# A change to a kernel

A Trainium2 kernel in raw Bass. Each change is traced through the code before it is run; then its result is given, and at the end why.

## The inputs

From the reference program:

~~~python
kernel_name = 'mk_seq_postln_d1_jaxref_r8_fb465f'
_drawn_inputs = setup_inputs
def setup_inputs(seed: int=0):
    np.random.seed(seed)
    _w = jnp.asarray
    def _L0_attn_setup():
        import jax, jax.numpy as jnp
        import numpy as np
        HEADS = 16
        DIM_HEAD = 64
        HEIGHT = 16
        KERNEL = 5
        DILATION = 1
        ALPHA = 32 ** 2
        def stable_softmax(t, axis=-1, alpha=ALPHA):
            t = t / alpha
            t = t - jax.lax.stop_gradient(jnp.max(t, axis=axis, keepdims=True))
            return jax.nn.softmax(t * alpha, axis=axis)
        key = jax.random.key(seed)
        ks = jax.random.split(key, 5)
        b, n, dim = (4, 4097, 128)
        inner = HEADS * DIM_HEAD
        x = jax.random.normal(ks[0], (b, n, dim), dtype=jnp.float32)
        w_qkv = jax.random.normal(ks[1], (dim, 3 * inner), dtype=jnp.float32) * dim ** (-0.5)
        w_out = jax.random.normal(ks[2], (inner, dim), dtype=jnp.float32) * inner ** (-0.5)
        b_out = jax.random.normal(ks[3], (dim,), dtype=jnp.float32) * 0.02
        w_th = jax.random.normal(ks[4], (HEADS, HEADS), dtype=jnp.float32) * HEADS ** (-0.5)
        return {'x': x, 'w_qkv': w_qkv, 'w_out': w_out, 'b_out': b_out, 'w_th': w_th}
    _L0_attn_in = _L0_attn_setup()
    def _L0_ffn_setup():
        import jax, jax.numpy as jnp
        import numpy as np
        EPS = 1e-08
        def _ternary_linear(x, w):
            alpha = jnp.mean(jnp.abs(w))
            w_t = jnp.sign(w) * (jnp.abs(w) > 0.5 * alpha).astype(w.dtype)
            w_q = w + jax.lax.stop_gradient(w_t - w)
            d = x.shape[-1]
            rms = jnp.sqrt(jnp.sum(x * x, axis=-1, keepdims=True)) / jnp.sqrt(jnp.asarray(d, x.dtype))
            x_norm = x / (rms + EPS)
            return jnp.einsum('bsd,fd->bsf', x_norm, w_q)
        key = jax.random.key(seed)
        k1, k2, k3 = jax.random.split(key, 3)
        d_model, d_ff = (128, 512)
        B, S = (4, 512)
        x = jax.random.normal(k1, (B, S, d_model), dtype=jnp.float32)
        w_up = jax.random.normal(k2, (d_ff, d_model), dtype=jnp.float32) * 0.02
        w_down = jax.random.normal(k3, (d_model, d_ff), dtype=jnp.float32) * 0.02
        return {'x': x, 'w_up': w_up, 'w_down': w_down}
    _L0_ffn_in = _L0_ffn_setup()
    _d = {'L0_attn_x': _L0_attn_in['x'], 'L0_attn_w_qkv': _L0_attn_in['w_qkv'], 'L0_attn_w_out': _L0_attn_in['w_out'], 'L0_attn_b_out': _L0_attn_in['b_out'], 'L0_attn_w_th': _L0_attn_in['w_th'], 'L0_ffn_w_up': _L0_ffn_in['w_up'], 'L0_ffn_w_down': _L0_ffn_in['w_down']}
    _x0 = _d['L0_attn_x']
    _d['L0_attn_x'] = jax.random.normal(jax.random.fold_in(jax.random.key(seed), 1), (2, 1024, 128), dtype=_x0.dtype)
    del _x0
    return _d
def setup_inputs(seed=0):
    import zlib
    import numpy as np
    out = dict(_drawn_inputs(seed))
    spreads = {}
    factors = {'L0_attn_b_out': 2.782}
    for name, (base, spread) in spreads.items():
        noise = np.random.default_rng([zlib.crc32(name.encode()), seed]).standard_normal(out[name].shape)
        drawn = base * np.exp(spread * noise) if base else spread * noise
        out[name] = jnp.asarray(drawn.astype(out[name].dtype))
    for name, factor in factors.items():
        out[name] = (out[name] * factor).astype(out[name].dtype)
    return out
~~~

## The kernel

This version passes the check below. Parts that the changes do not touch are left out, as marked.

~~~python
import concourse.bass as bass
from concourse import mybir
from contextlib import ExitStack
F32 = mybir.dt.float32
F32R = mybir.dt.float32r
BF16 = mybir.dt.bfloat16
ALU = mybir.AluOpType
ACT = mybir.ActivationFunctionType
AX = mybir.AxisListType
RADD = bass.bass_isa.ReduceOp.add
B, N, D = 2, 1024, 128
H, DH = 16, 64
INNER = H * DH
FF = 512
P = 128
BLK = 16
SEG = BLK + 1
WIN = 3 * SEG - 1
PITCH = 64
IL = 8
# ... lines 21 to 23 left out
CHUNK = 256
CBLK = CHUNK // BLK
CPAIR = CBLK // 2
STEP_BLK = 4
SLOTS = IBLK // STEP_BLK
TILES = 2 * STEP_BLK
# ... lines 30 to 32 left out
EPS_LN, EPS_RMS = 1e-5, 1e-8
TPI = ITER_TOK // P
CT = CHUNK // P
CHUNKS = B * N // CHUNK
STEPS = CHUNKS * 4
LAG = 2
O_LAG = 6
F_LAG = 10
NT = B * N // P
FT = FF // P
def attention_ffn(nc, x, w_qkv, w_out, b_out, w_th, w_up, w_down, out, pt_rows):
    ctx = ExitStack()
    with ctx:
        def sb(name, shape, dt=F32):
            return ctx.enter_context(nc.sbuf_tensor(name, shape, dt))
        def sem(name):
            return ctx.enter_context(nc.semaphore(name))
        ident = sb("ident", [P, P])
# ... lines 51 to 56 left out
        ones = sb("ones", [P, P])
# ... lines 58 to 60 left out
        exps = sb("exps", [P, 2, CT])
# ... lines 62 to 73 left out
        xw = [sb(f"xw{i}", [P, CPAIR, 2, P], F32R) for i in range(2)]
        raw = sb("raw", [P, CPAIR, P])
        xr = sb("xr", [P, CT, P])
        attnS = sb("attnS", [P, CHUNK])
        res = [sb(f"res{i}", [P, CT, P]) for i in range(2)]
        x1n = sb("x1n", [P, CT, P])
        x1Th = sb("x1Th", [P, CHUNK], F32R)
# ... lines 81 to 95 stand in the diff
            wT = pb("wT", [P, 24, P])
            w_sb = [pb(f"w_sb{i}", [P, INNER]) for i in range(2)]
            PT = pb("PT", [P, H, P])
            wo_p = pb("wo_p", [P, 8, IL, H])
            w_sb.append(pb("w_sb2", [P, INNER]))
            wo_sb = pb("wo_sb", [P, 8, P])
            R = pb("R", [P, H, P])
            w_ff = pb("w_ff", [P, 2, FF])
            tern = pb("tern", [P, 2, FF])
            xq = pb("xq", [P, NT, P])
        with ExitStack() as last:
# ... lines 107 to 112 stand in the diff
            CTh, CTl = [], []
            for i in range(2):
                CTh.append(ab(f"CTh{i}", [P, H, CHUNK], F32R))
                CTl.append(ab(f"CTl{i}", [P, H, CHUNK], F32R))
            AT = ab("AT", [P, 2, 512], F32R)
# ... lines 118 to 122 left out
        bank = [ctx.enter_context(nc.psum_tensor(f"bank{i}", [P, 512], F32)) for i in range(8)]
        S_BANK, F_BANK, Y_BANK, T_BANK, C_BANK, O_BANK = 0, 1, [2, 3], 4, [5, 6], 7
# ... lines 125 to 129 left out
        s_fill, s_eva, s_evd = map(sem, ("s_fill", "s_evac_act", "s_evac_dve"))
# ... lines 131 to 134 left out
        s_raw, s_xwh, s_xwl, s_ones = map(sem, ("s_raw", "s_xw_high", "s_xw_low", "s_ones"))
        s_Y, s_Ye = sem("s_Y"), sem("s_Ye")
        s_S, s_max, s_sub, s_exp, s_sum, s_rec, s_norm = map(sem, (
            "s_S", "s_max", "s_sub", "s_exp", "s_sum", "s_rec", "s_norm"))
        s_T, s_ATh, s_ATl = map(sem, ("s_T", "s_ATh", "s_ATl"))
        s_C, s_CTh, s_CTl = map(sem, ("s_C", "s_CTh", "s_CTl"))
        s_O = sem("s_O")
        s_xr = sem("s_xr")
        f_stage, f_aT, f_res, f_st, f_var, f_vin, f_roots, f_rms, f_inv, f_rn, f_x1n, f_x1 = map(sem, (
            "f_stage", "f_aT", "f_res", "f_st", "f_var", "f_vin", "f_roots", "f_rms", "f_inv", "f_rn", "f_x1n", "f_x1"))
        f_xT, f_xTh, f_xTl, f_up, f_gelu, f_gh, f_gl, f_sq, f_sum = map(sem, (
            "f_xT", "f_xTh", "f_xTl", "f_up", "f_gelu", "f_gh", "f_gl", "f_sq", "f_sum"))
        f_dn, f_dS, f_back, f_hss, f_hroot, f_hden, f_hinv, f_y2, f_st2, f_agg2, f_var2, f_rstd2, f_out, f_store = map(sem, (
            "f_dn", "f_dS", "f_back", "f_hss", "f_hroot", "f_hden", "f_hinv", "f_y2", "f_st2", "f_agg2", "f_var2",
            "f_rstd2", "f_out", "f_store"))
        s_eps = sem("s_eps")
        FILLS = ([("x", 0, 0, "AD")]
                 + [("w", i, (2, 3, 4, 5)[i], "ADAD"[i]) for i in range(4)]
                 + [("g", i, (6, 7, 0, 1)[i], "AD") for i in range(4)])
        BETWEEN = [[("x", 1, 4, "AD"), ("w", 4, 5, "A")],
                   [("w", 5, 6, "D")],
                   [("p", 0, 7, "A"), ("p", 1, 1, "D")],
                   [("p", 2, 4, "A"), ("p", 3, 5, "D")]]
# ... lines 158 to 166 left out
        def read_no(who, kind, i):
            return sum(who in f[3] for f in ALLF[:fill_no(kind, i)])
# ... lines 169 to 177 left out
        def need(eng, semaphore, count):
            if count > 0:
                eng.wait_ge(semaphore, count)
# ... lines 181 to 188 left out
        def landed(c):
            return 16 * sum(pieces(*divmod(d, 2)) for d in range(c + 1))
        def row_parts(n):
            return 3 if n % 4 == 3 else 1
# ... lines 193 to 212 stand in the diff
            return Yb[chunk_par][:, :, IL * h0:IL * h0 + 2 * IL].rearrange("p t (h i) -> p h t i", i=IL)
# ... lines 214 to 221 stand in the diff
        @block.sync
        def _(sp):
            def x_load(b):
                t0 = b * (NT // B)
                sp.dma_start(xq[:, t0:t0 + TPI, :], x[b, 1:1 + ITER_TOK, :].rearrange("(m p) c -> p m c", p=P)).then_inc(s_xq[2 * b], 16)
                if b == 0:
                    sp.dma_start(w_sb[1][:, :], w_qkv[:, INNER:2 * INNER]).then_inc(s_wqkv[1], 16)
                sp.dma_start(xq[:, t0 + TPI:t0 + 7, :], x[b, 1 + ITER_TOK:897, :].rearrange("(m p) c -> p m c", p=P)).then_inc(s_xq[2 * b + 1], 16)
                sp.dma_start(xq[0:127, t0 + 7, :], x[b, 897:1024, :]).then_inc(s_xq[2 * b + 1], 16)
# ... lines 231 to 238 left out
            def window(I, par):
                b = I // 2
                for q in range(2):
                    for a in range(3):
                        s0 = 1 + (I % 2) * ITER_TOK + par * CHUNK + BLK * (q + a - 2)
                        own = slice(64 * q + SEG * a, 64 * q + SEG * a + BLK)
                        if s0 < 1:
                            sp.dma_start(raw[own, 0, :], zrow[0:BLK, :]).then_inc(s_raw, 16)
                            first, last = 1, CPAIR
# ... lines 248 to 258 left out
                    if I % 2 == 0 and par == 0:
                        row = 64 * q + BLK
# ... lines 261 to 270 left out
            flat = out.rearrange("b n c -> (b n) c")
            def residual_rows(n):
                need(sp, f_res, n)
                b, t0 = n // 4, 1 + n % 4 * CHUNK
                if n % 4 < 3:
                    sp.dma_start(xr[:, :, :], x[b, t0:t0 + CHUNK, :].rearrange("(m p) c -> p m c", p=P)).then_inc(s_xr, 16)
                else:
                    sp.dma_start(xr[:, 0, :], x[b, t0:t0 + P, :]).then_inc(s_xr, 16)
                    sp.dma_start(xr[0:P - 1, 1, :], x[b, t0 + P:N, :]).then_inc(s_xr, 16)
                    sp.dma_start(xr[P - 1:P, 1, :], x[b, 0:1, :]).then_inc(s_xr, 16)
            def store(n):
                sp.wait_ge(f_out, CT * (n + 1))
# ... lines 283 to 293 stand in the diff
            residual_rows(0)
            for c in range(1, CHUNKS):
                next_window(c)
# ... lines 297 to 300 left out
            store(CHUNKS - 5)
            residual_rows(CHUNKS - 2)
            store(CHUNKS - 4)
            residual_rows(CHUNKS - 1)
            for n in range(CHUNKS - 3, CHUNKS):
                store(n)
            sp.wait_ge(f_store, rows_done(CHUNKS - 1))
        @block.gpsimd
        def _(pool):
            nc.gpsimd.memset(ident[:, :], 0.0).then_inc(s_pool, 1)
            pool.wait_ge(s_pool, 1)
            nc.gpsimd.affine_select(out=ident[:, :], in_=ident[:, :], compare_op=ALU.not_equal, fill=1.0,
                                    base=0, pattern=[[-1, P]], channel_multiplier=1).then_inc(s_ident, 1)
            nc.gpsimd.memset(zrow[:, :], 0.0).then_inc(s_zero, 1)
            nc.gpsimd.memset(raw[:, :, :], 0.0).then_inc(s_raw0, 1)
            nc.gpsimd.memset(xT17[:, 0:3:2, 0:2, 0:BLK], 0.0).then_inc(s_zero, 1)
            nc.gpsimd.memset(sel[:, :], 0.0).then_inc(s_const, 1)
            nc.gpsimd.memset(ones[:, :], 1.0).then_inc(s_ones, 1)
# ... lines 319 to 348 left out
            tt = nc.gpsimd.tensor_tensor
# ... lines 350 to 353 left out
            def variance_roots(n):
                pool.wait_ge(f_vin, 2 * (n + 1))
                need(pool, f_x1, CT * n)
                tt(roots[:, :, :], var_in[:, :, :], exps[:, :, :], ALU.pow).then_inc(f_roots, 1)
            def hidden_low(n, t):
                pool.wait_ge(f_gh, 2 * n + t + 1)
                need(pool, f_dn, n)
                o = slice(2 * t, 2 * t + 2)
                tt(gTl[n == 6][:, o, :], gT[n == 6][:, o, :], f32(gTh[n == 6][:, o, :]), ALU.subtract).then_inc(f_gl, 1)
            def squares(n, t):
                pool.wait_ge(f_gl, 2 * n + t + 1)
                o = slice(2 * t, 2 * t + 2)
                tt(gT[n == 6][:, o, :], gT[n == 6][:, o, :], gT[n == 6][:, o, :], ALU.mult).then_inc(f_sq, 1)
                pool.wait_ge(f_sq, 2 * n + t + 1)
                tt(gT[n == 6][:, 2 * t, :], gT[n == 6][:, 2 * t, :], gT[n == 6][:, 2 * t + 1, :], ALU.add).then_inc(f_sum, 1)
            def hidden_root(n):
                pool.wait_ge(f_hss, n + 1)
# ... lines 371 to 414 stand in the diff
            copy = lambda o, i, **k: nc.scalar.activation(o, i, ACT.Copy, **k)
            act.dma_start(w_sb[0][:, :], w_qkv[:, 0:INNER]).then_inc(s_wqkv[0], 16)
            for b in range(B):
                act.dma_start(xq[127:128, (b + 1) * (NT // B) - 1, :], x[b, 0:1, :]).then_inc(s_xq[2 * b + 1], 16)
            act.dma_start(w_sb[2][:, :], w_qkv[:, 2 * INNER:3 * INNER]).then_inc(s_wqkv[2], 16)
            for b in range(B):
                act.dma_start(x0T[:, b:b + 1], x[b, 0, :].unsqueeze(1)).then_inc(s_x0T, 16)
# ... lines 422 to 443 left out
            for b in range(8):
                act.wait_ge(s_Y, b + 1)
                copy(Y_out(b, 0, 2 * b), bank[Y_BANK[b % 2]][:, :].rearrange("p (h t i) -> p h t i", h=2, i=IL)).then_inc(s_Ye, 1)
                if b % 2 == 1:
                    fills(BETWEEN[b // 2])
            def ct_hi(s):
                if s % 4 == 0:
# ... lines 451 to 457 stand in the diff
            def y_out(s, b):
                if s < STEPS - 4:
                    if s % 4 == 0 and b == 0:
                        need(act, s_S, s)
                    part = 8 + 2 * s + b
                    act.wait_ge(s_Y, part + 1)
                    copy(Y_out(b, part // 8 % 2, 2 * (part % 8)),
                         bank[Y_BANK[b]][:, :].rearrange("p (h t i) -> p h t i", h=2, i=IL)).then_inc(s_Ye, 1)
            def stage(n):
                act.wait_ge(s_O, n + 1)
                need(act, f_aT, n)
                add_bias = lambda o, i: nc.scalar.activation(o, i, ACT.Identity, bias=b_sb[:, 0:1])
                if n % 4 < 3:
                    add_bias(attnS[:, :], bank[O_BANK][:, 0:CHUNK]).then_inc(f_stage, 1)
                else:
                    add_bias(attnS[:, 0:CHUNK - 1], bank[O_BANK][:, 0:CHUNK - 1])
                    add_bias(attnS[:, CHUNK - 1:CHUNK], bosT[:, n // 4:n // 4 + 1]).then_inc(f_stage, 1)
            def x1_hi(n):
                act.wait_ge(f_xT, n + 1)
                need(act, f_up, 2 * n)
# ... lines 478 to 534 stand in the diff
            v = nc.vector
            dve.wait_ge(s_ident, 1)
            v.tensor_reduce(sel8[:, :], ident[:, :].rearrange("p (g k) -> p k g", k=IL), AX.X, ALU.add).then_inc(s_sel8, 1)
            def fills(fs):
                for kind, i, bk, who in fs:
# ... lines 540 to 595 left out
            for k in range(2):
                v.tensor_reduce(tsum[:, k:k + 1], w_ff[:, k, :], AX.X, ALU.add, apply_absolute_value=True).then_inc(s_asum, 1)
            def ternary():
# ... lines 599 to 601 left out
                for k in range(2):
                    v.scalar_tensor_tensor(out=w_ff[:, k, :], in0=w_ff[:, k, :], scalar=tsum[:, 4 + k:5 + k],
                                           in1=tern[:, k, :], op0=ALU.is_gt, op1=ALU.subtract).then_inc(s_tern, 1)
# ... lines 605 to 611 stand in the diff
                v.tensor_tensor(AT[:, 1, :], bank[T_BANK][:, :], f32(AT[:, 0, :]),
                                ALU.subtract).then_inc(s_ATl, 1)
            def shift(s):
                k = s % 2
                scores = bank[S_BANK][:, 0:TILES * WIN].rearrange("p (t w) -> p t w", w=WIN)
# ... lines 617 to 627 left out
            def residual(n):
# ... lines 629 to 642 left out
            def up_input(n):
                dve.wait_ge(f_roots, n + 1)
                for i in range(CT):
                    v.scalar_tensor_tensor(out=rms[:, i:i + 1], in0=roots[:, 1, i:i + 1], scalar=roots[:, 0, i:i + 1],
                                           in1=eps_rms[:, i:i + 1], op0=ALU.mult, op1=ALU.add).then_inc(f_rms, 1)
                dve.wait_ge(f_rms, CT * (n + 1))
                v.reciprocal(inv[:, :], rms[:, :]).then_inc(f_inv, 1)
                dve.wait_ge(f_inv, n + 1)
                v.tensor_tensor(rn[:, :], inv[:, :], roots[:, 0, :], ALU.mult).then_inc(f_rn, 1)
                dve.wait_ge(f_rn, n + 1)
                for i in range(CT):
                    v.tensor_scalar(x1n[:, i, :], res[n % 2][:, i, :], mv[:, i, 0:1], rn[:, i:i + 1], ALU.subtract,
                                    ALU.mult).then_inc(f_x1n, 1)
            def layernorm(n):
                for i in range(CT):
                    v.tensor_scalar(res[n % 2][:, i, :], res[n % 2][:, i, :], mv[:, i, 0:1], roots[:, 0, i:i + 1], ALU.subtract,
                                    ALU.mult).then_inc(f_x1, 1)
            def x1_lo(n):
                dve.wait_ge(f_xTh, n + 1)
                v.tensor_tensor(x1Tl[:, :], at_bank(n)[:, 0:CHUNK], f32(x1Th[:, :]), ALU.subtract).then_inc(f_xTl, 1)
            def hidden_high(n, t):
                dve.wait_ge(f_gelu, 2 * n + t + 1)
                need(dve, f_dn, n)
                o = slice(2 * t, 2 * t + 2)
                v.tensor_copy(gTh[n == 6][:, o, :], gT[n == 6][:, o, :]).then_inc(f_gh, 1)
            def hidden_low(n, t):
                dve.wait_ge(f_gh, 2 * n + t + 1)
                need(dve, f_dn, n)
                o = slice(2 * t, 2 * t + 2)
                v.tensor_tensor(gTl[n == 6][:, o, :], gT[n == 6][:, o, :], f32(gTh[n == 6][:, o, :]), ALU.subtract).then_inc(f_gl, 1)
            def hidden_sum(n):
                dve.wait_ge(f_back, n + 1)
                need(dve, f_hroot, n)
                v.tensor_scalar(hss[:, :], dn_bank(n)[:, CHUNK:CHUNK + CT], 1.0 / FF, None, ALU.mult).then_inc(f_hss, 1)
            def second(n):
                dve.wait_ge(f_hroot, n + 1)
                v.tensor_scalar(hden[:, :], hroot[:, :], EPS_RMS, None, ALU.add).then_inc(f_hden, 1)
                dve.wait_ge(f_hden, n + 1)
# ... lines 681 to 768 stand in the diff
            mm = nc.tensor.matmul
            def split3(o, wh, wl, rh, rl, start=True, stop=True, **k):
                mm(o, wh, rh, start=start, stop=False, **k)
                mm(o, wh, rl, start=False, stop=False, **k)
                return mm(o, wl, rh, start=False, stop=stop, **k)
            def y_part(bk, chunk_cols, h0):
                for n in range(2):
                    ins = split3(bank[Y_BANK[bk]][:, CHUNK * n:CHUNK * (n + 1)], Gh[:, h0 + n, :], Gl[:, h0 + n, :],
                                 xTh[:, chunk_cols], xTl[:, chunk_cols])
                ins.then_inc(s_Y, 1)
            def fills(fs):
                for kind, i, bk, who in fs:
# ... lines 781 to 785 left out
                    if kind == "x":
# ... lines 787 to 789 left out
                        for k in range(4):
                            ins = nc.tensor.transpose(bnk[:, P * k:P * k + P], xq[:, 4 * i + k, :], ident[:, :])
# ... lines 792 to 859 left out
            def transposes(s):
                pe.wait_ge(s_norm, s + 1)
                need(pe, s_ATl, s)
                for r in range(2):
                    for f in range(2):
                        o = bank[T_BANK][:, 256 * r:256 * r + 256].rearrange("p (h s) -> p h s", s=BLK)
                        k = 4 * r + 2 * f
                        ins = nc.tensor.transpose(o[:, :, IL * f:IL * f + IL],
                                                  E[s % 2][:, k:k + 2, :].rearrange("p t w -> p (t w)"), ident[:, :])
                ins.then_inc(s_T, 1)
            def scores(s):
# ... lines 871 to 882 left out
                if s % (2 * SLOTS) == 0:
                    ins = mm(bank[S_BANK][:, 0:TILES * WIN], sel[:, :], mask[:, :], start=False, stop=True, skip_group_check=True)
                else:
                    late = slice(2 * SEG - 1, WIN)
                    ins = mm(bank[S_BANK][:, 0:TILES * WIN].rearrange("p (t w) -> p t w", w=WIN)[:, :, late], sel[:, :],
                             mask[:, :].rearrange("p (t w) -> p t w", w=WIN)[:, :, late],
                             start=False, stop=True, skip_group_check=True)
# ... lines 890 to 896 stand in the diff
                    m, col = 2 * (s % 4) + r, slice(256 * r, 256 * r + 256)
                    for n, (a, c) in enumerate(((0, 0), (1, 0), (0, 1))):
# ... lines 899 to 905 stand in the diff
            def o_part(n, p):
                if p == 0:
                    pe.wait_ge(s_CTl, 8 * (n + 1))
                    need(pe, f_stage, n)
                for h in range(4 * p, 4 * p + 4):
                    ins = split3(bank[O_BANK][:, 0:CHUNK], Mh[:, h, :], Ml[:, h, :], CTh[n % 2][:, h, :], CTl[n % 2][:, h, :],
                                 start=(h == 0), stop=(h == H - 1))
                if p == 3:
# ... lines 914 to 920 stand in the diff
                ins.then_inc(f_aT, 1)
            def x1_T(n):
                pe.wait_ge(f_x1n, CT * (n + 1))
                for i in range(CT):
                    ins = nc.tensor.transpose(at_bank(n)[:, P * i:P * i + P], x1n[:, i, :], ident[:, :])
                ins.then_inc(f_xT, 1)
            def up(n, t):
                pe.wait_ge(f_xTl, n + 1)
                need(pe, f_gelu, 2 * n + (t if n < 5 else 0))
                for f in range(2):
                    o = up_bank(n, t)[:, CHUNK * f:CHUNK * f + CHUNK]
                    w = wuT[:, P * (2 * t + f):P * (2 * t + f) + P]
                    mm(o, w, x1Th[:, :], start=True, stop=False)
# ... lines 934 to 977 stand in the diff
                    pe.wait_ge(s_eva, read_no("A", "m", 3))
                    pe.wait_ge(s_evd, read_no("D", "m", 3))
                if s == F_LAG:
# ... lines 981 to 1021 stand in the diff
    import concourse.bacc as bacc
    from concourse.bass_utils import run_bass_kernel_spmd
    nc = bacc.Bacc("TRN2", target_bir_lowering=False, num_devices=1)
    arrays, args = {}, []
    for name in _INS:
        a = np.ascontiguousarray(inputs[name])
        arrays[f"in_{name}"] = a
        args.append(nc.dram_tensor(f"in_{name}", a.shape, mybir.dt.from_np(a.dtype), kind="ExternalInput").ap())
# ... lines 1030 to 1034 left out
~~~

## The check

Each version is built for the chip and then run in the instruction-level simulator with its race detector on. The run must end, and the outputs must be finite and agree with the reference within bounds. A version can fail by a data race, a semaphore race, a deadlock, NaN or inf, wrong values, a read of memory that it has not written, or a refusal by the build. The simulator fills memory that was never written with NaN and refuses most reads of bytes that still belong to an earlier tile.

## Change 1, to the kernel above

~~~diff
--- before.py
+++ after.py
@@ -81,15 +81,16 @@
         x1Tl = sb("x1Tl", [P, CHUNK], F32R)
         gT, gTh, gTl = [sb("gT", [P, FT, CHUNK])], [sb("gTh", [P, FT, CHUNK], F32R)], [sb("gTl", [P, FT, CHUNK], F32R)]
         dS = sb("dS", [P, CHUNK])
-        y2 = sb("y2", [P, CT, P])
+        y2 = [sb(f"y2_{i}", [P, CT, P]) for i in range(2)]
         st = sb("st", [P, CT, 6])
         mv = sb("mv", [P, CT, 2])
         st2 = sb("st2", [P, CT, 6])
-        mv2 = sb("mv2", [P, CT, 2])
+        mv2 = [sb(f"mv2_{i}", [P, CT, 2]) for i in range(2)]
         var_in = sb("var_in", [P, 2, CT])
         roots = sb("roots", [P, 2, CT])
-        rms, inv, rn, hss, hroot, hden, hinv, var2, rstd2 = [sb(name, [P, CT]) for name in (
-            "rms", "inv", "rn", "hss", "hroot", "hden", "hinv", "var2", "rstd2")]
+        rms, inv, rn, hss, hroot, hden, hinv, var2 = [sb(name, [P, CT]) for name in (
+            "rms", "inv", "rn", "hss", "hroot", "hden", "hinv", "var2")]
+        rstd2 = [sb(f"rstd2_{i}", [P, CT]) for i in range(2)]
         with ExitStack() as prep:
             def pb(name, shape, dt=F32):
                 return prep.enter_context(nc.sbuf_tensor(name, shape, dt))
@@ -107,6 +108,7 @@
             gT.append(last.enter_context(nc.sbuf_tensor("gT6", [P, FT, CHUNK], F32)))
             gTh.append(last.enter_context(nc.sbuf_tensor("gTh6", [P, FT, CHUNK], F32R)))
             gTl.append(last.enter_context(nc.sbuf_tensor("gTl6", [P, FT, CHUNK], F32R)))
+            gsq = last.enter_context(nc.sbuf_tensor("gsq", [P, FT, CHUNK], F32))
         with ExitStack() as attention:
             def ab(name, shape, dt=F32):
                 return attention.enter_context(nc.sbuf_tensor(name, shape, dt))
@@ -193,20 +195,22 @@
         def rows_done(n):
             return 16 * sum(row_parts(m) for m in range(n + 1))
         def o_parts(s):
-            if s < 30:
+            if s < 26:
                 return [divmod(s - O_LAG, 4)] if s >= O_LAG else []
-            return [(6, 2 * (s - 30)), (6, 2 * (s - 30) + 1)]
+            return {26: [(5, 0), (5, 1)], 27: [(5, 2), (5, 3)], 30: [(6, 0), (6, 1)], 31: [(6, 2), (6, 3)]}.get(s, [])
         def ffn(s):
-            return divmod(s - F_LAG, 4) if s >= F_LAG else (-1, -1)
-        UP_BANK = {5: (1, 2), 6: (2, 3), 7: (5, 6)}
-        AT_BANK = {6: 0, 7: 4}
-        DN_BANK = {6: 0, 7: 4}
+            first = [F_LAG + 4 * n for n in range(5)] + [28]
+            return [(n, s - f) for n, f in enumerate(first) if 0 <= s - f < 6]
+        UP_BANK = {5: (2, 3), 6: (0, 1), 7: (5, 6)}
+        AT_BANK = {5: 2, 6: 3, 7: 4}
         def up_bank(n, t):
             return bank[UP_BANK.get(n, (F_BANK, F_BANK))[t]]
         def at_bank(n):
             return bank[AT_BANK.get(n, F_BANK)]
         def dn_bank(n):
-            return bank[DN_BANK.get(n, F_BANK)]
+            return at_bank(n)
+        def c_bank(s, q):
+            return bank[q if s == 30 else C_BANK[q]]
         def heads(i):
             return [8 * (i // 2) + i % 2 + 2 * k for k in range(4)]
         def Y_out(b, chunk_par, h0):
@@ -214,8 +218,8 @@
         def ct_view(buf, sc, q):
             v = buf[:, :, :].rearrange("p h (r q s) -> p h r q s", q=2, s=BLK)
             return v[:, :, 2 * sc:2 * sc + 2, q, :].rearrange("p h r s -> p r h s")
-        def c_view(bk):
-            return bank[C_BANK[bk]][:, :].rearrange("p (r h s) -> p r h s", r=2, s=BLK)
+        def c_view(s, q):
+            return c_bank(s, q)[:, :].rearrange("p (r h s) -> p r h s", r=2, s=BLK)
         def f32(ap):
             return ap.bitcast(F32)
         block = ctx.enter_context(nc.Block())
@@ -283,11 +287,11 @@
                 r0 = n // 4 * N
                 t0 = r0 + 1 + n % 4 * CHUNK
                 if n % 4 < 3:
-                    sp.dma_start(flat[t0:t0 + CHUNK, :].rearrange("(m p) c -> p m c", p=P), y2[:, :, :]).then_inc(f_store, 16)
+                    sp.dma_start(flat[t0:t0 + CHUNK, :].rearrange("(m p) c -> p m c", p=P), y2[n % 2][:, :, :]).then_inc(f_store, 16)
                 else:
-                    sp.dma_start(flat[t0:t0 + P, :], y2[:, 0, :]).then_inc(f_store, 16)
-                    sp.dma_start(flat[t0 + P:r0 + N, :], y2[0:P - 1, 1, :]).then_inc(f_store, 16)
-                    sp.dma_start(flat[r0:r0 + 1, :], y2[P - 1:P, 1, :]).then_inc(f_store, 16)
+                    sp.dma_start(flat[t0:t0 + P, :], y2[n % 2][:, 0, :]).then_inc(f_store, 16)
+                    sp.dma_start(flat[t0 + P:r0 + N, :], y2[n % 2][0:P - 1, 1, :]).then_inc(f_store, 16)
+                    sp.dma_start(flat[r0:r0 + 1, :], y2[n % 2][P - 1:P, 1, :]).then_inc(f_store, 16)
             def next_window(c):
                 sp.wait_ge(s_xwl, c)
                 window(*divmod(c, 2))
@@ -371,44 +375,35 @@
                 tt(hroot[:, :], hss[:, :], exps[:, 1, :], ALU.pow).then_inc(f_hroot, 1)
             def last_root(n):
                 pool.wait_ge(f_var2, n + 1)
-                need(pool, f_out, CT * n)
-                tt(rstd2[:, :], var2[:, :], exps[:, 0, :], ALU.pow).then_inc(f_rstd2, 1)
+                need(pool, f_out, CT * (n - 1))
+                tt(rstd2[n % 2][:, :], var2[:, :], exps[:, 0, :], ALU.pow).then_inc(f_rstd2, 1)
             for s in range(STEPS):
-                n, k = ffn(s)
-                if k == 0 and n > 0:
-                    hidden_root(n - 1)
-                    last_root(n - 1)
-                if k == 3:
-                    hidden_low(n, 0)
-                    squares(n, 0)
-                    hidden_low(n, 1)
+                for n, k in ffn(s):
+                    if k == 4:
+                        hidden_root(n)
+                        last_root(n)
+                    if k == 3:
+                        hidden_low(n, 0)
+                        squares(n, 0)
+                        hidden_low(n, 1)
                 normalise(s)
-                if k == 3:
-                    squares(n, 1)
-                if k == 0:
-                    variance_roots(n)
+                for n, k in ffn(s):
+                    if k == 3:
+                        squares(n, 1)
+                    if k == 0:
+                        variance_roots(n)
                 c = (s + 2) // 4
                 if s % 4 == 2 and c < CHUNKS:
                     rows_high(c)
                 if s % 4 == 3 and (s + 1) // 4 < CHUNKS:
                     rows_low((s + 1) // 4)
-            hidden_low(5, 0)
             variance_roots(6)
-            hidden_low(5, 1)
-            squares(5, 0)
-            squares(5, 1)
             hidden_root(5)
-            hidden_low(6, 0)
-            hidden_low(6, 1)
             last_root(5)
-            squares(6, 0)
-            squares(6, 1)
+            variance_roots(7)
             hidden_root(6)
-            variance_roots(7)
+            hidden_root(7)
             last_root(6)
-            squares(7, 0)
-            squares(7, 1)
-            hidden_root(7)
             last_root(7)
         @block.scalar
         def _(act):
@@ -451,7 +446,7 @@
                     need(act, s_O, s // 4 - 1)
                 for q in range(2):
                     act.wait_ge(s_C, 2 * s + 1 + q)
-                    copy(ct_view(CTh[s // 4 % 2], s % 4, q), c_view(q)).then_inc(s_CTh, 1)
+                    copy(ct_view(CTh[s // 4 % 2], s % 4, q), c_view(s, q)).then_inc(s_CTh, 1)
             def at_hi(s):
                 act.wait_ge(s_T, s + 1)
                 copy(AT[:, 0, :], bank[T_BANK][:, :]).then_inc(s_ATh, 1)
@@ -478,57 +473,74 @@
                 copy(x1Th[:, :], at_bank(n)[:, 0:CHUNK]).then_inc(f_xTh, 1)
             def gelu(n, t):
                 act.wait_ge(f_up, 2 * n + t + 1)
-                need(act, f_back, n if n < 6 else n - 1)
+                need(act, f_back, {6: 0, 7: 6}.get(n, n))
                 nc.scalar.activation(gT[n == 6][:, 2 * t:2 * t + 2, :], up_bank(n, t)[:, :].rearrange("p (f c) -> p f c", f=2),
                                      ACT.Gelu).then_inc(f_gelu, 1)
+            def hidden_high(n, t):
+                act.wait_ge(f_gelu, 2 * n + t + 1)
+                o = slice(2 * t, 2 * t + 2)
+                copy(gTh[n == 6][:, o, :], gT[n == 6][:, o, :]).then_inc(f_gh, 1)
+            def squares(n, t):
+                act.wait_ge(f_gelu, 2 * n + t + 1)
+                need(act, f_back, n)
+                o = slice(2 * t, 2 * t + 2)
+                nc.scalar.activation(gsq[:, o, :], gT[n == 6][:, o, :], ACT.Square).then_inc(f_sum, 1)
             def down_out(n):
                 act.wait_ge(f_dn, n + 1)
                 need(act, f_back, n)
                 copy(dS[:, :], dn_bank(n)[:, 0:CHUNK]).then_inc(f_dS, 1)
             act.wait_ge(s_small, 32)
             for s in range(STEPS):
-                n, k = ffn(s)
-                if k == 0:
-                    if n > 0:
-                        down_out(n - 1)
-                    stage(n)
-                if k == 2:
-                    x1_hi(n)
+                for n, k in ffn(s):
+                    if k == 4:
+                        down_out(n)
+                    if k == 0:
+                        stage(n)
+                    if k == 2:
+                        x1_hi(n)
                 if s == LAG + 1:
                     act.wait_ge(s_pt, 16)
                 if s > LAG:
                     ct_hi(s - LAG - 1)
                 if s >= LAG:
                     at_hi(s - LAG)
-                if k == 3:
-                    gelu(n, 1)
+                for n, k in ffn(s):
+                    if k == 3:
+                        gelu(n, 1)
                 y_out(s, 0)
+                if s % 4 == 3:
+                    y_out(s, 1)
                 e = E[s % 2][:, :, 0:WIN]
                 act.wait_ge(s_sub, s + 1)
                 nc.scalar.activation(e, e, ACT.Exp).then_inc(s_exp, 1)
-                y_out(s, 1)
+                if s % 4 < 3:
+                    y_out(s, 1)
                 if s < len(IN_STEP):
                     fills(IN_STEP[s])
-                if k == 2:
-                    gelu(n, 0)
-            x1_hi(5)
+                for n, k in ffn(s):
+                    if k == 2:
+                        gelu(n, 0)
+            at_hi(30)
+            ct_hi(29)
             stage(6)
-            ct_hi(29)
-            at_hi(30)
-            gelu(5, 0)
-            gelu(5, 1)
+            at_hi(31)
             ct_hi(30)
-            at_hi(31)
+            down_out(5)
+            ct_hi(31)
             x1_hi(6)
-            ct_hi(31)
-            down_out(5)
+            stage(7)
             gelu(6, 0)
+            hidden_high(6, 0)
             gelu(6, 1)
+            hidden_high(6, 1)
+            squares(6, 0)
+            squares(6, 1)
             down_out(6)
-            stage(7)
             x1_hi(7)
             gelu(7, 0)
             gelu(7, 1)
+            squares(7, 0)
+            squares(7, 1)
             down_out(7)
         @block.vector
         def _(dve):
@@ -605,7 +617,7 @@
             def ct_lo(s):
                 for q in range(2):
                     dve.wait_ge(s_CTh, 2 * s + 1 + q)
-                    v.tensor_tensor(ct_view(CTl[s // 4 % 2], s % 4, q), c_view(q),
+                    v.tensor_tensor(ct_view(CTl[s // 4 % 2], s % 4, q), c_view(s, q),
                                     ct_view(f32(CTh[s // 4 % 2][:, :, :]), s % 4, q), ALU.subtract).then_inc(s_CTl, 1)
             def at_lo(s):
                 dve.wait_ge(s_ATh, s + 1)
@@ -681,88 +693,88 @@
                 v.reciprocal(hinv[:, :], hden[:, :]).then_inc(f_hinv, 1)
                 dve.wait_ge(f_hinv, n + 1)
                 dve.wait_ge(f_x1, CT * (n + 1))
-                need(dve, f_store, rows_done(n - 1))
-                for i in range(CT):
-                    v.scalar_tensor_tensor(out=y2[:, i:i + 1, :], in0=dn_bank(n)[:, P * i:P * i + P].unsqueeze(1),
+                need(dve, f_store, rows_done(n - 2))
+                for i in range(CT):
+                    v.scalar_tensor_tensor(out=y2[n % 2][:, i:i + 1, :], in0=dn_bank(n)[:, P * i:P * i + P].unsqueeze(1),
                                            scalar=hinv[:, i:i + 1], in1=res[n % 2][:, i:i + 1, :],
                                            op0=ALU.mult, op1=ALU.add).then_inc(f_y2, 1)
                 for i in range(CT):
                     dve.wait_ge(f_y2, CT * n + 1 + i)
-                    v.bn_stats(st2[:, i, :], y2[:, i, :]).then_inc(f_st2, 1)
+                    v.bn_stats(st2[:, i, :], y2[n % 2][:, i, :]).then_inc(f_st2, 1)
                 dve.wait_ge(f_st2, CT * (n + 1))
                 for i in range(CT):
-                    v.bn_aggr(mv2[:, i, :], st2[:, i, :]).then_inc(f_agg2, 1)
+                    v.bn_aggr(mv2[n % 2][:, i, :], st2[:, i, :]).then_inc(f_agg2, 1)
                 dve.wait_ge(f_agg2, CT * (n + 1))
                 need(dve, f_rstd2, n)
-                v.tensor_scalar(var2[:, :], mv2[:, :, 1], EPS_LN, None, ALU.add).then_inc(f_var2, 1)
+                v.tensor_scalar(var2[:, :], mv2[n % 2][:, :, 1], EPS_LN, None, ALU.add).then_inc(f_var2, 1)
             def result(n):
                 dve.wait_ge(f_rstd2, n + 1)
                 for i in range(CT):
-                    v.tensor_scalar(y2[:, i, :], y2[:, i, :], mv2[:, i, 0:1], rstd2[:, i:i + 1], ALU.subtract,
+                    v.tensor_scalar(y2[n % 2][:, i, :], y2[n % 2][:, i, :], mv2[n % 2][:, i, 0:1], rstd2[n % 2][:, i:i + 1], ALU.subtract,
                                     ALU.mult).then_inc(f_out, 1)
             dve.wait_ge(s_eps, 1)
             for s in range(STEPS):
-                n, k = ffn(s)
-                if k == 1 and n > 0:
-                    result(n - 1)
-                if k == 2:
-                    x1_lo(n)
-                if k == 3:
-                    hidden_high(n, 0)
+                for n, k in ffn(s):
+                    if k == 5:
+                        result(n)
+                    if k == 2:
+                        x1_lo(n)
+                    if k == 3:
+                        hidden_high(n, 0)
                 if s == LAG + 1:
                     dve.wait_ge(s_pt, 16)
                 if s > LAG:
                     ct_lo(s - LAG - 1)
                 if s >= LAG:
                     at_lo(s - LAG)
-                if k == 0 and n > 0:
-                    hidden_sum(n - 1)
-                if k == 1:
-                    up_input(n)
-                if k == 3:
-                    hidden_high(n, 1)
+                for n, k in ffn(s):
+                    if k == 4:
+                        hidden_sum(n)
+                    if k == 1:
+                        up_input(n)
+                    if k == 3:
+                        hidden_high(n, 1)
                 shift(s)
-                if k == 0 and n > 0:
-                    second(n - 1)
+                for n, k in ffn(s):
+                    if k == 4:
+                        second(n)
                 total(s)
                 if s < len(IN_STEP):
                     fills(IN_STEP[s])
-                if s == 0:
+                if s == 1:
                     ternary()
-                if k == 0:
-                    residual(n)
-                if k == 1:
-                    layernorm(n)
-            x1_lo(5)
+                for n, k in ffn(s):
+                    if k == 0:
+                        residual(n)
+                    if k == 1:
+                        layernorm(n)
+            at_lo(30)
             ct_lo(29)
-            at_lo(30)
+            at_lo(31)
+            ct_lo(30)
+            ct_lo(31)
             residual(6)
-            hidden_high(5, 0)
-            hidden_high(5, 1)
+            hidden_sum(5)
             up_input(6)
-            ct_lo(30)
-            at_lo(31)
+            layernorm(6)
             x1_lo(6)
-            layernorm(6)
-            ct_lo(31)
-            hidden_sum(5)
             second(5)
-            hidden_high(6, 0)
-            hidden_high(6, 1)
+            residual(7)
+            hidden_low(6, 0)
+            hidden_low(6, 1)
             result(5)
+            up_input(7)
             hidden_sum(6)
-            second(6)
-            residual(7)
-            up_input(7)
             x1_lo(7)
             layernorm(7)
-            result(6)
             hidden_high(7, 0)
             hidden_low(7, 0)
             hidden_high(7, 1)
             hidden_low(7, 1)
+            second(6)
             hidden_sum(7)
             second(7)
+            result(6)
             result(7)
         @block.tensor
         def _(pe):
@@ -890,7 +902,10 @@
                 ins.then_inc(s_S, 1)
             def c_part(s):
                 pe.wait_ge(s_ATl, s + 1)
-                need(pe, s_CTl, 2 * s)
+                need(pe, s_CTl, 2 * s if s < 30 else 60)
+                if s == 30:
+                    pe.wait_ge(s_sub, STEPS)
+                    pe.wait_ge(f_y2, CT * 5)
                 if s % 4 == 0:
                     pe.wait_ge(s_xwl, s // 4 + 1)
                 for r in range(2):
@@ -899,7 +914,7 @@
                         ins = []
                         for q in range(2):
                             row = slice(64 * q, 64 * q + WIN)
-                            ins.append(mm(bank[C_BANK[q]][:, col], xw[s // 4 % 2][row, m, c, :], AT[row, a, col],
+                            ins.append(mm(c_bank(s, q)[:, col], xw[s // 4 % 2][row, m, c, :], AT[row, a, col],
                                           start=(n == 0), stop=(n == 2)))
                 for i in ins:
                     i.then_inc(s_C, 1)
@@ -914,7 +929,7 @@
                     ins.then_inc(s_O, 1)
             def attn_back(n):
                 pe.wait_ge(f_stage, n + 1)
-                if n < 6:
+                if n < 5:
                     need(pe, f_y2, CT * n)
                 for i in range(CT):
                     ins = nc.tensor.transpose(at_bank(n)[:, P * i:P * i + P], attnS[:, P * i:P * i + P], ident[:, :])
@@ -934,44 +949,53 @@
                     ins = mm(o, w, x1Tl[:, :], start=False, stop=True)
                 ins.then_inc(f_up, 1)
             def down(n):
-                if n < 5:
-                    pe.wait_ge(f_gelu, 2 * n + 2)
+                pe.wait_ge(f_gelu, 2 * n + 2)
                 for k in range(FT):
                     pe.wait_ge(f_gl, 2 * n + k // 2 + 1)
                     mm(dn_bank(n)[:, 0:CHUNK], wdT[:, k, :], gTh[n == 6][:, k, :], start=(k == 0), stop=False)
                     ins = mm(dn_bank(n)[:, 0:CHUNK], wdT[:, k, :], gTl[n == 6][:, k, :], start=False, stop=(k == FT - 1))
                 ins.then_inc(f_dn, 1)
-            def down_back(n):
+            def back(n):
                 pe.wait_ge(f_dS, n + 1)
+                for i in range(CT):
+                    ins = nc.tensor.transpose(dn_bank(n)[:, P * i:P * i + P], dS[:, P * i:P * i + P], ident[:, :])
+                return ins
+            def square_sum(n):
                 pe.wait_ge(f_sum, 2 * n + 2)
-                for i in range(CT):
-                    nc.tensor.transpose(dn_bank(n)[:, P * i:P * i + P], dS[:, P * i:P * i + P], ident[:, :])
-                for i in range(CT):
-                    for t in range(2):
+                parts = [gT[0][:, 2 * t, :] for t in range(2)] if n < 6 else [gsq[:, f, :] for f in range(FT)]
+                for i in range(CT):
+                    for t, part in enumerate(parts):
                         for lo in range(0, P, 32):
                             ins = mm(dn_bank(n)[lo:lo + 32, CHUNK + i:CHUNK + i + 1],
-                                     gT[n == 6][:, 2 * t, P * i + lo:P * i + lo + 32], ones[:, 0:1],
-                                     start=(t == 0), stop=(t == 1), skip_group_check=True)
-                ins.then_inc(f_back, 1)
+                                     part[:, P * i + lo:P * i + lo + 32], ones[:, 0:1],
+                                     start=(t == 0), stop=(t == len(parts) - 1), skip_group_check=True)
+                return ins
+            def back_and_sum(n):
+                back(n)
+                square_sum(n).then_inc(f_back, 1)
+            def sum_and_back(n):
+                square_sum(n)
+                back(n).then_inc(f_back, 1)
             for s in range(STEPS):
-                n, k = ffn(s)
                 if s == LAG:
-                    pe.wait_ge(s_eva, read_no("A", "x", 2))
-                    pe.wait_ge(s_evd, read_no("D", "x", 2))
+                    pe.wait_ge(s_eva, read_no("A", "p", 2))
+                    pe.wait_ge(s_evd, read_no("D", "p", 3))
                 if s >= LAG:
                     transposes(s - LAG)
                 scores(s)
-                if k == 0 and n > 0:
-                    down_back(n - 1)
-                if k == 2:
-                    up(n, 0)
-                if k == 3:
-                    up(n, 1)
+                for n, k in ffn(s):
+                    if k == 4:
+                        back_and_sum(n)
+                    if k == 3:
+                        up(n, 1)
                 if s < STEPS - 4:
                     for b in range(2):
                         pe.wait_ge(s_Ye, 2 * s + b + 7)
                         c = (s // 4 + 1) % 6
                         y_part(b, slice(c * CHUNK, c * CHUNK + CHUNK), 4 * (s % 4) + 2 * b)
+                for n, k in ffn(s):
+                    if k == 2:
+                        up(n, 0)
                 if s < len(IN_STEP):
                     fills(IN_STEP[s])
                 if s == O_LAG:
@@ -981,41 +1005,41 @@
                     pe.wait_ge(s_evd, read_no("D", "x", 3))
                 for part in o_parts(s):
                     o_part(*part)
-                if k == 0:
-                    attn_back(n)
-                if k == 1:
-                    x1_T(n)
-                if k == 3:
-                    down(n)
+                for n, k in ffn(s):
+                    if k == 0:
+                        if n == 5:
+                            pe.wait_ge(s_Ye, 64)
+                        attn_back(n)
+                    if k == 1:
+                        x1_T(n)
                 if s >= LAG:
                     c_part(s - LAG)
+                for n, k in ffn(s):
+                    if k == 3 and n < 5:
+                        down(n)
             transposes(30)
-            pe.wait_ge(s_Ye, 64)
-            up(5, 0)
-            up(5, 1)
-            pe.wait_ge(s_sub, STEPS)
+            c_part(30)
+            pe.wait_ge(f_gelu, 12)
             attn_back(6)
-            c_part(30)
             transposes(31)
-            x1_T(6)
+            down(5)
             c_part(31)
-            down(5)
-            up(6, 0)
-            up(6, 1)
+            back_and_sum(5)
             o_part(7, 0)
             o_part(7, 1)
-            down_back(5)
             o_part(7, 2)
+            x1_T(6)
+            o_part(7, 3)
+            up(6, 0)
+            attn_back(7)
+            up(6, 1)
             down(6)
-            o_part(7, 3)
-            down_back(6)
-            pe.wait_ge(s_ATl, STEPS)
-            attn_back(7)
+            sum_and_back(6)
             x1_T(7)
             up(7, 0)
             up(7, 1)
             down(7)
-            down_back(7)
+            sum_and_back(7)
 _INS = ["L0_attn_x", "L0_attn_w_qkv", "L0_attn_w_out", "L0_attn_b_out", "L0_attn_w_th", "L0_ffn_w_up", "L0_ffn_w_down"]
 def kernel(**inputs):
     import numpy as np
~~~

### Trace

1. The hunks in order.
 - `y2`, `mv2` and `rstd2` become pairs; `gsq` (4 KiB a partition) joins `last`.
 - `o_parts`, `ffn`, `UP_BANK`, `AT_BANK` and `dn_bank` change, and `c_bank` puts step 30 into banks 0 and 1.
 - `store` takes `y2[n % 2]`.
 - Pool: `last_root` waits for `f_out` at `CT * (n - 1)`; its tail no longer squares.
 - Act: `gelu` waits change; `hidden_high` and `squares` are added; `y_out(s, 1)` moves at `s % 4 == 3`; new tail.
 - DVE: `second` waits for `rows_done(n - 2)`; `ternary` moves to step 1; new tail.
 - PE: `c_part(30)` gains waits; `back_and_sum` and `sum_and_back` replace `down_back`; new order.

2. Schedule. `first` is 10, 14, 18, 22, 26, 28. At s=14 the list is (0,4),(1,0); at s=28 it is (4,2),(5,0); at s=31 it is (4,5),(5,3). Chunk 5 therefore reaches `down` only in the tail, which calls `down(5)`; the loop guards with `n < 5`. `o_parts` gives chunk 5 at 26 and 27. `o_part(5,0)` needs `s_CTl` 48, supplied by `ct_lo(23)` at s=26, from `c_part(23)` at s=25. No cycle there.

3. Does `gsq` sit on live bytes? `last` closes before `attention` opens, so its four 4 KiB buffers and `CTh0` (16*256*4 = 16384 bytes) share addresses. Chunk 6 uses `CTh[0]`. Act runs `stage(6)`, which waits for `s_O` 7, before `gelu(6,0)` and `squares(6,0)`, and `o_part(6,3)` supplies that count. DVE writes `gTl6` only after `f_gh` 13, which Act raises after the same wait. The overlay is ordered.

4. Mixed incrementers. `f_gh` is DVE up to 12, Act for 13 and 14, DVE again for 15. Act's 13 follows `down_out(5)`, which waits for `f_dn` 6, which follows `f_gl` 12 and so `f_gh` 12. DVE's 15 has `need(dve, f_dn, 7)`, after `f_gl` 14. `f_sum` 13 on Act has `need(act, f_back, 6)`, after PE has waited for `f_sum` 12. These three handovers are closed.

5. Banks at the end of the loop. `attn_back(5)` enters bank 2 after `s_Ye` 64. `up(5,0)` overwrites the same bank after `f_xTl` 6, and `down(5)` after `f_gelu` 12. `c_part(30)` takes bank 0 after `s_sub` 32 and bank 1 after `f_y2` 10, which is `second(4)` at s=30. `up(6,*)` returns to banks 0 and 1 after `o_part(7,0)` has waited for `s_CTl` 64. `attn_back(7)` loses its explicit `s_ATl` wait, but `c_part(31)` earlier on PE waits for `s_ATl` 32.

6. Tail deadlock. `at_hi(31)` needs `transposes(31)`, which follows `attn_back(6)`, which needs `stage(6)`, issued before `at_hi(31)`. `c_part(30)` needs `ct_lo(29)`, which needs `ct_hi(29)`, fed by `c_part(29)` at s=31. `stage(7)` needs `s_O` 8, and `o_part(7,3)` follows `x1_T(6)`, whose `up_input(6)` needs `residual(6)` and Pool's `variance_roots(6)`. These proceed.

7. Now the store semaphore. Before, `second(n)` waited for `rows_done(n-1)`, so every earlier store had landed before `y2` was rewritten, and `store(n)` could be issued only after that. At most one store was in flight. After, `second(n)` waits for `rows_done(n-2)`, while `store(n)` opens with `sp.wait_ge(f_out, CT * (n + 1))` and no printed wait on `f_store` precedes its DMAs.

8. Run n=0,1,2. `store(0)` goes out after `f_out` 2. `second(1)` calls `need(dve, f_store, rows_done(-1))`, which is 0, so no wait. `result(1)` raises `f_out` to 4 and `store(1)` may be issued with `store(0)` still unfinished. `second(2)` then waits for `rows_done(0)` = 16. Which transfer supplies that 16? Both increment `f_store` by 16, and both may be in flight. The Trainium skill's DMA page says that completion is not FIFO per issuing engine, and that two DMAs in flight sharing one semaphore can fill each other's count. So 16 need not mean that `store(0)` has read `y2[0]`, which `second(2)` overwrites.

9. Is there another line that orders them? `mv2`, `rstd2` and `f_out` concern engines only. `next_window` waits for `s_xwl`, and `residual_rows` for `f_res`. Lines 297 to 300 are left out and are not assumed to wait. The same pattern recurs at n=3 (32, with stores 1 and 2). At n=5, `rows_done(3)` is 16*(1+1+1+3) = 96, with `store(4)` possibly adding. The final wait is for the whole total and is sound. Other printed DMA groups avoid run-ahead: `s_raw` through `s_xwl`, `s_xr` through `f_res`, `s_xq` by separate semaphores.

10. `sum_and_back`. For n=6, `down(6)` ends in bank 3 and raises `f_dn` 7; Act's `down_out(6)` then reads bank 3 columns 0 to 255. PE goes straight on to `square_sum(6)`, which waits only for `f_sum` 14, raised before `down_out(6)`. Its matmuls write bank 3 columns 256 and 257 on all partitions. The `f_dS` wait comes only later, inside `back`. Nothing orders the Act read and the PE write in one bank and quadrant, which the Trainium skill's PSUM page calls a collision even at disjoint columns. The older order waited for `f_dS` first. The same holds for n=7 in bank 4. This is a second fault, late in the run.

11. Smaller items. `y_out` reordering keeps part order, so `s_Ye` counts hold. Act `Square` and `Copy` on SBUF are legal. `gsq` is written in full by both `squares` calls before `square_sum` reads four slices.

12. Two faults remain: the `f_store` wait that either of two unfinished stores can meet, first at n=2, and the tail's bank sharing. The first is met many steps earlier, so a semaphore race is the forecast; a bank conflict is the next candidate if DMA increments of one queue are taken as ordered.

Verdict before the run: it fails with a semaphore race (chance of passing: 14 in 100).

### Result

The version failed with a semaphore race.

~~~text
SemaphoreRace: DVE (I-1581) waits for semaphore $185 f_store >= 16, which can be met by SP (I-132) (incremented it to 16) and also by SP (I-145) (incremented it to 32): on hardware the wait may pass after either.
~~~

## Trying a fix

Steps 7 and 8 found it. DVE's f_store >= 16 in second(2) is rows_done(0); SP's increments to 16 and 32 are store(0) and store(1), unordered. A wait in store(n) for rows_done(n - 1) orders all stores and keeps both y2 buffers. Step 10's bank sharing is mended too, with an earlier f_dS wait.

~~~diff
--- before.py
+++ after.py
@@ -285,4 +285,5 @@
             def store(n):
                 sp.wait_ge(f_out, CT * (n + 1))
+                need(sp, f_store, rows_done(n - 1))
                 r0 = n // 4 * N
                 t0 = r0 + 1 + n % 4 * CHUNK
@@ -975,4 +976,5 @@
                 square_sum(n).then_inc(f_back, 1)
             def sum_and_back(n):
+                pe.wait_ge(f_dS, n + 1)
                 square_sum(n)
                 back(n).then_inc(f_back, 1)
~~~

Each store's increments now follow all those that DVE's wait counts, so every rows_done(n - 2) has one meaning; three-part stores are counted whole. The new SP wait needs only DMAs already issued, and down_out needs nothing from square_sum of its chunk, so neither wait closes a cycle. No buffer grows. The risk is another fault in the reordered tail that the first message hid; its printed handovers appear ordered, which favours a pass. Chance of passing: 80 in 100.

The patched version passed the check.

The run confirms that the added wait closes the race on `f_store`, and it shows no deadlock; the patched version was not run on a chip. The patch cures the fault, but only one store's group is now in flight: it gives up overlap between stores, while `second(n)` may still overlap `store(n - 1)`. The `f_dS` wait holds `square_sum` behind `down_out` for chunks 6 and 7. It was not run alone, so its need in the check is unproven.

## Why change 1 failed

The deciding rule, from the message and the Trainium skill's DMA page, is that two DMAs in flight on one semaphore can satisfy a wait before the earlier has landed, since completion is not FIFO per issuing engine. Before the change, `rows_done(n - 1)` in `second(n)` covered every issued store, so only one group was outstanding. A chip could overwrite `y2[0]` while `store(0)` still reads it; not run.

The trace in hindsight. Steps 7 and 8 decided it, naming the exact wait, count and pair of stores. Step 9 set aside the left-out lines 297 to 300 and assumed nothing from them; the message confirms that nothing there closes the race.

Step 10's second fault, `square_sum(6)` writing bank 3 while `down_out(6)` may read it, is supported by the printed code, but no run tested it: the patched version closes it together with the first, through `pe.wait_ge(f_dS, n + 1)`. That version passed with the tail order otherwise unchanged, which agrees with the handover and deadlock closures of steps 4 to 6.

To carry over. When a buffer fed to DMA is doubled and the wait on its completion is relaxed by one trip, check whether two transfers can now be in flight on one semaphore; if so, an intermediate count does not say which has landed. Either each slot gets its own semaphore, or every transfer that the wait does not count is ordered after the wait or after the counted transfers have landed.
